# A change to a kernel

A Trainium2 kernel in raw Bass. Each change is traced through the code before it is run; then its result is given, and at the end why.

## The inputs

From the reference program:

~~~python
kernel_name = 'mk_macaron_d1_jaxref_r4_1d1b89'
~~~

The reference program's inputs, by name, type and shape:

~~~text
L0_attn_x: float32 [4, 1024, 256]
L0_attn_Wq: float32 [256, 256]
L0_attn_Wk: float32 [256, 256]
L0_attn_Wv: float32 [256, 256]
L0_attn_Wa: float32 [256, 512]
L0_attn_Wg: float32 [256, 256]
L0_attn_Wo: float32 [256, 256]
L0_attn_ln1_scale: float32 [256]
L0_attn_ln1_bias: float32 [256]
L0_attn_W1: float32 [256, 1024]
L0_attn_b1: float32 [1024]
L0_attn_W2: float32 [1024, 256]
L0_attn_b2: float32 [256]
L0_attn_ln2_scale: float32 [256]
L0_attn_ln2_bias: float32 [256]
L0_ffn_gate_w: float32 [256, 8]
L0_ffn_gate_b: float32 [8]
L0_ffn_w1: float32 [8, 256, 1024]
L0_ffn_b1: float32 [8, 1024]
L0_ffn_w2: float32 [8, 1024, 256]
L0_ffn_b2: float32 [8, 256]
~~~

## The kernel

This version passes the check below. Parts that the changes do not touch are left out, as marked.

~~~python
from contextlib import ExitStack
import concourse.bass as bass
from concourse import mybir
F32 = mybir.dt.float32
F32R = mybir.dt.float32r
BF16 = mybir.dt.bfloat16
I32 = mybir.dt.int32
ALU = mybir.AluOpType
ACT = mybir.ActivationFunctionType
AX = mybir.AxisListType.X
P = 128
BATCH, SEQ, D, F = 4, 1024, 256, 1024
N = BATCH * SEQ
NE, CAP = 8, 160
SLOTS = NE * CAP
KD, KF = D // P, F // P
NT = N // P
BT = 512
JT = BT // P
NB = N // BT
XB = 2
FIRST_FULL, LAST_FULL = 2, 5
RB = 4
ST = SLOTS // P
# ... lines 25 to 31 stand in the diff
GE = 4
NG = NE // GE
GT = GE * CAP // P
GS = GE * CAP
QT = 2
QW = QT * P
RE, IM, KK, VV, GG, QQ = range(6)
NPR = 6
WE = KD * F + KF * D
TWO_PI = 6.2831845
HALF_PI = 1.5707963
TURN = 0.15915494309189535
SIGN = -2147483648
TINY = 1e-30
LN_EPS, LN_EPS_IN = 1e-6, 1e-5
BIG = 8192.0
FIRST_STEPS = (
    (0, "load_z", 0), (0, "z_stats", 0), (1, "load_z", 0), (2, "load_z", 0), (0, "z_norm", 0), (0, "z_turn", 0),
# ... lines 50 to 70 left out
STEPS = (
# ... lines 72 to 75 left out
    (-2, "gelu", 6), (-2, "logits", 0), (-1, "wo", 0), (0, "project", 5), (-2, "split", 6), (-2, "down", 1),
# ... lines 77 to 85 left out
    (-2, "logits", 1), (3, "load_z", 0), (1, "project", 2), (1, "read", 2), (-1, "out_norm", 0), (-1, "up", 4),
)
LAST_STEPS = (
# ... lines 89 to 92 left out
    (-5, "gelu", 6), (-5, "logits", 0), (-4, "wo", 0), (-3, "project", 5), (-5, "split", 6), (-5, "down", 1),
# ... lines 94 to 102 left out
    (-4, "out_stats", 0), (-4, "mix_split", 1), (-5, "logits", 1), (-2, "project", 2), (-2, "read", 2),
# ... lines 104 to 107 left out
    (-3, "gated", 1), (-4, "gelu", 6), (-4, "logits", 0), (-3, "wo", 0), (-2, "project", 5), (-4, "split", 6),
# ... lines 109 to 117 left out
    (-4, "logits", 1), (-1, "project", 2), (-1, "read", 2), (-3, "out_norm", 0), (-3, "up", 4), (-3, "up", 5),
# ... lines 119 to 121 left out
    (-2, "gated", 0), (-1, "read", 4), (-1, "fold", 4), (-2, "gated", 1), (-3, "gelu", 6), (-3, "logits", 0),
# ... lines 123 to 130 left out
    (-1, "turns", 0), (-2, "out_stats", 0), (-2, "mix_split", 1), (-3, "logits", 1), (-2, "out_norm", 0),
    (-1, "busy", 4), (-2, "up", 4), (-2, "up", 5), (-1, "turned_back", 0), (-1, "scan", 0), (-1, "scan", 1), (-2, "gelu", 4),
    (-2, "gelu", 5), (-2, "split", 4), (-1, "rotate", 0), (-2, "next_turn", 0), (-1, "back", 0), (-2, "split", 5),
    (-2, "up", 6), (-2, "up", 7), (-1, "gated", 0), (-1, "gated", 1), (-2, "gelu", 6), (-2, "logits", 0),
    (-1, "busy", 27), (-1, "wo", 0), (-2, "split", 6), (-2, "down", 1), (-2, "gelu", 7), (-2, "split", 7), (-1, "mix_stats", 0),
    (-1, "choose", 0), (-1, "mix_norm", 0), (-1, "mix_turn", 0), (-2, "out_stats", 1), (-1, "wo", 1),
    (-1, "mix_split", 0), (-1, "up", 0), (-1, "up", 1), (-2, "out_norm", 1), (-1, "gelu", 0), (-1, "gelu", 1),
    (-1, "split", 0), (-1, "split", 1), (-1, "up", 2), (-1, "up", 3), (-1, "gelu", 2), (-1, "split", 2),
    (-1, "gelu", 3), (-1, "split", 3), (-1, "count", 0), (-1, "mix_stats", 1), (-1, "place", 0),
    (-2, "next_turn", 1), (-1, "down", 0), (-1, "mix_norm", 1), (-1, "mix_turn", 1), (-1, "out_stats", 0),
    (-1, "mix_split", 1), (-2, "logits", 1), (-1, "out_norm", 0), (-1, "busy", -7), (-1, "up", 4), (-1, "up", 5), (-1, "gelu", 4),
    (-1, "gelu", 5), (-1, "split", 4), (-1, "next_turn", 0), (-1, "split", 5), (-1, "hot", 0), (-1, "up", 6),
    (-1, "up", 7), (-1, "gelu", 6), (-1, "logits", 0), (-1, "split", 6), (-1, "down", 1), (-1, "list_tokens", 0),
    (-1, "busy", -7), (-1, "gelu", 7), (-1, "split", 7), (-1, "rows", 0), (-1, "out_stats", 1),
    (-1, "out_norm", 1), (-1, "next_turn", 1), (-1, "logits", 1),
    (-1, "list_rows", 0),
# ... lines 147 to 154 left out
    def after(self, n=None):
# ... lines 156 to 186 left out
        self.scattered = scattered
def norm_rows(nc, out, x, mean, rstd):
    return nc.vector.tensor_scalar(out, x, mean, rstd, ALU.subtract, ALU.mult)
def macaron_kernel(nc, x, wq, wk, wv, wa, wg, wo, ln1_s, ln1_b, w1, b1, w2, b2, ln2_s, ln2_b,
                   gate_w, gate_b, ew1, eb1, ew2, eb2, out):
    x_mid = nc.dram_tensor("x_mid", [N, D], F32, kind="Internal").ap()
    z_mid = nc.dram_tensor("z_mid", [N, D], F32, kind="Internal").ap()
    xf = x.rearrange("b s d -> (b s) d")
    outf = out.rearrange("b s d -> (b s) d")
    ctx = ExitStack()
    with ctx:
        def sb(name, shape, dt, c=ctx):
            return c.enter_context(nc.sbuf_tensor(name, shape, dt))
        cst = dict(
            ident=sb("ident", [P, P], F32),
            iota_p=sb("iota_p", [P, P, CT], BF16),
            before_m1=sb("before_m1", [P, P], BF16),
            ones=sb("ones", [P, P], F32), ones_h=sb("ones_h", [P, P], BF16),
# ... lines 205 to 211 stand in the diff
            b1t=sb("b1t", [P, NE * KF], F32), b2t=sb("b2t", [P, NE * KD], F32),
            eps_in=sb("eps_in", [P, ST], F32), eps_ln=sb("eps_ln", [P, ST], F32),
            minus_half=sb("minus_half", [P, ST], F32),
            logits=sb("logits", [P, NT, NE], F32),
            ln1s=sb("ln1s", [P, KD], F32), ln1b=sb("ln1b", [P, KD], F32), b1=sb("b1_t", [P, KF], F32),
        )
        w_in_h, w_in_l = sb("w_in_h", [P, KD, NPR * D], F32R), sb("w_in_l", [P, KD, NPR * D], F32R)
        wo_f = sb("wo_f", [P, KD, D], F32)
        w1_h, w1_l = sb("w1_h", [P, KD, F], F32R), sb("w1_l", [P, KD, F], F32R)
        w2_h, w2_l = sb("w2_h", [P, KF, D], F32R), sb("w2_l", [P, KF, D], F32R)
        ring0 = sb("ring0", [P, WE], F32)
        dense = dict(w_in_h=w_in_h, w_in_l=w_in_l, wo_f=wo_f, w1_h=w1_h, w1_l=w1_l,
                     w2_h=w2_h, w2_l=w2_l)
        dense_src = (wa, wk, wv, wg, wq, wo, w1, w2)
        bank = [ctx.enter_context(nc.psum_tensor(f"bank{k}", [P, 512], F32)) for k in range(8)]
        sems, sems_first = ctx.enter_context(Semaphores(nc)), Semaphores(nc)
        block = ctx.enter_context(nc.Block())
        first = expert_half(nc, 0, sems_first, xf, x_mid, xf, (ln1_s, ln1_b, b1), bank, cst, ring0, gate_w, gate_b, ew1,
                            eb1, ew2, eb2, dense, dense_src)
        block.sync(first.sync)
        block.gpsimd(first.gpsimd)
        block.scalar(first.scalar)
        @block.vector
        def _(v):
            for _ in first.vector(v):
                pass
        @block.tensor
        def _(pe):
            for _ in first.tensor(pe):
                pass
        def second():
            return expert_half(nc, 1, sems, outf, outf, None, None, bank, cst, ring0, gate_w, gate_b, ew1, eb1, ew2,
                               eb2, None, None)
        attention(nc, x_mid, z_mid, outf, bank, cst, dense, ring0, ew1, ew2, w1, b2, ln1_b, ln2_s, ln2_b, block, sems,
                  sems_first, first.scattered, second)
def expert_half(nc, turn, sems, src, dst, copy_from, norms, bank, cst, ring0, gate_w, gate_b, ew1, eb1, ew2, eb2,
                     dense, dense_src):
    first = turn == 0
    with ExitStack() as ctx:
        def sb(name, shape, dt):
            return ctx.enter_context(nc.sbuf_tensor(f"{name}_{turn}", shape, dt))
# ... lines 253 to 257 left out
        mask, seen = sb("mask", [P, NT * NE], BF16), sb("seen", [P, NT * NE], BF16)
        top, best, base, pos, late, tile_f, total, prob = [sb(f"r1{k}", [P, NT], F32) for k in range(8)]
# ... lines 260 to 263 left out
        val_gate = sb("val_gate", [P, NT, 3, ST], BF16)
        if not first:
            sb("live", [P, LIVE], F32)
        hot = sb("hot", [P, NT * P], BF16)
        val_tok = sb("val_tok", [P, NT, 2, ST], BF16)
        val_row = xo[:].rearrange("p a d -> p (a d)")[:, 0:NT * 6 * ST // 2].bitcast(BF16).rearrange(
            "p (t v a) -> p t v a", v=6, a=ST)
        part = sb("part", [P, NT, NPART], BF16)
        warm = sb("warm", [P, 2], F32)
        scratch = eot[:].rearrange("p k n -> p (k n)")
        shifted_l, exp_l, top_l, pos_l = [scratch[:, k * NT * NE:(k + 1) * NT * NE] for k in range(4)]
        row_f = sb("row_f", [P, NT], BF16)
        slot_i, tile_i = [sb(f"r1i{k}", [P, NT], I32) for k in range(2)]
        rest = [sb(f"rest{k}", [P, NT, 2], F32) for k in range(2)]
        grest = [sb(f"grest{k}", [P, NT], F32) for k in range(2)]
        hot_a = scratch[:, 4 * NT * NE:4 * NT * NE + NT * ST // 2].bitcast(BF16).rearrange("p (t a) -> p t a", a=ST)
        routes, rows = ROUTES[turn], ROWS[turn]
        def groups(ts):
            return [(t, min(t + CT, ts[1])) for t in range(*ts, CT)]
        route_groups = [g for ts in routes for g in groups(ts)]
        row_groups = [g for ts in rows for g in groups(ts)]
        group_of = {t: g for g in route_groups for t in range(*g)}
        def hot_group(g):
            return hot[:, g[0] * P:g[1] * P].rearrange("p (r t) -> p r t", t=g[1] - g[0])
        def by_tile(t, ts):
            return by_expert(t, ts).rearrange("p e t -> p t e")
# ... lines 290 to 295 stand in the diff
        empty, ids = sb("empty", [P, ST], F32), sb("ids", [P, ST], F32)
        idx_g, idx_s = sb("idx_g", [P, ST], I32), sb("idx_s", [P, ST], I32)
        if first:
            st = sb("st", [P, 2 * JT, 6], F32)
            gate_wide = sb("gate_wide", [P, KD, 2 * NB * NE // 2 - NE], F32)
            lgt = [xg[:].rearrange("p a d -> p (a d)")[:, k * P:(k + 1) * P] for k in range(2)]
            xc = [sb(f"xc{k}", [P, JT, D], F32) for k in range(RB)]
            xc += [ring[GE - 1][:, k * JT * D:(k + 1) * JT * D].rearrange("p (j d) -> p j d", j=JT) for k in range(NB - RB)]
            xt = [hid[:, k].rearrange("p m n -> p (m n)")[:, 0:KD * BT].rearrange("p (k n) -> p k n", k=KD)
                  for k in range(2)]
        made, ones_made, ident_made = sem("made"), sem("ones_made"), sem("ident_made")
        ln1_in = sem("ln1_in")
        wo_in = sem("wo_in")
        gp_in = sem("gp_in")
        x_in = [sem(f"x_in{k}") for k in range(NB)]
        stored = sem("stored")
        w_in = [sem(f"w_in{k}") for k in range(GE)]
        raw_in = [sem(f"raw_in{k}") for k in range(RB)]
# ... lines 314 to 317 left out
        var_ready, rstd_ready = sem("var_ready"), sem("rstd_ready")
        tp_ready, xt_ready, gated, raw_lg, back_ready = (sem("tp_ready"), sem("xt_ready"), sem("gated"), sem("raw_lg"),
                                                         sem("back_ready"))
# ... lines 321 to 336 left out
        def slots(e):
            return slice(e % GE * CAP, (e % GE + 1) * CAP)
        def tiles_done(e):
            return (e + 1) * CAP // P
        def expert_steps():
            for a in TURN_IN[0]:
                yield "turn_in", a
            yield "up", 0
            yield "list_gates", 0
            for e in range(1, NE):
                if e == 1:
                    for a in TURN_IN[1]:
                        yield "turn_in", a
                yield "up", e
                if e == 1:
                    for a in TURN_IN[2]:
                        yield "turn_in", a
                yield "down", e - 1
                if e > 1:
                    for a in range(tiles_done(e - 3) if e > 2 else 0, tiles_done(e - 2)):
                        yield "turn_out", a
            yield "down", NE - 1
            for a in range(tiles_done(NE - 3) + 1, ST):
                yield "turn_out", a
# ... lines 361 to 364 left out
        def raw_pieces():
            hi, lo = dense["w_in_h"], dense["w_in_l"]
            wa, wk, wv, wg, wq, wo, w1, w2 = dense_src
            for half in range(2):
                c = slice(half * D, (half + 1) * D)
                yield wa[:, c].rearrange("(k p) n -> p k n", p=P), hi[:, :, c], lo[:, :, c]
            for at, w in ((KK, wk), (VV, wv), (GG, wg), (QQ, wq)):
                c = slice(at * D, (at + 1) * D)
                yield w.rearrange("(k p) n -> p k n", p=P), hi[:, :, c], lo[:, :, c]
            for part in range(2):
                c = slice(part * F // 2, (part + 1) * F // 2)
                yield w1[:, c].rearrange("(k p) n -> p k n", p=P), dense["w1_h"][:, :, c], dense["w1_l"][:, :, c]
            for part in range(2):
                c = slice(part * KF // 2, (part + 1) * KF // 2)
                yield (w2[part * F // 2:(part + 1) * F // 2, :].rearrange("(k p) n -> p k n", p=P),
                       dense["w2_h"][:, c, :], dense["w2_l"][:, c, :])
        pieces = list(raw_pieces()) if first else []
# ... lines 382 to 390 left out
        def sync_program(sp):
            if first:
                ln1_s, ln1_b, b1 = norms
                for n in range(NB):
# ... lines 395 to 401 left out
            if first:
# ... lines 403 to 405 left out
            for e in range(NE):
# ... lines 407 to 409 left out
                if first and e == GE - 1:
                    sp.wait_ge(tp_ready, NB * KD)
                    sp.wait_ge(var_ready, NB)
                    sp.wait_ge(stored, 16 * NB)
# ... lines 414 to 417 left out
                if first and e == GE - 1:
# ... lines 419 to 422 left out
                if first and e == GE:
                    raw_loads(sp, RB + 2, len(pieces))
        def gpsimd_program(pool):
            own = Chain(pool, gps)
            nc.gpsimd.memset(warm[:], 0.5).then_inc(warm_in, 1)
            if first:
                def put(t, pattern, base=0, rows=0):
                    own.step(nc.gpsimd.iota(t, pattern=pattern, base=base, channel_multiplier=rows,
                                            allow_small_or_imprecise_dtypes=True))
                nc.gpsimd.memset(cst["ones_h"][:], 1.0).then_inc(ones_made, 1)
                own.link(nc.gpsimd.memset(cst["ident"][:], 0.0))
                nc.gpsimd.affine_select(out=cst["ident"][:], in_=cst["ident"][:], compare_op=ALU.not_equal,
# ... lines 435 to 437 left out
                for t in cst["not_first"].values():
# ... lines 439 to 445 left out
                put(cst["tok"][:, :, 0], [[P, NT]])
                put(cst["tok"][:, :, 1], [[0, NT]], rows=1)
# ... lines 448 to 450 left out
                for t in cst["not_first"].values():
                    own.step(nc.gpsimd.memset(t[:, :, 0:1], 0.0))
                own.after()
                nc.gpsimd.memset(warm[:, 0:1], 0.5).then_inc(made, 1)
                put(cst["iota_p"][:], [[1, P], [0, CT]])
                own.after()
                nc.gpsimd.memset(warm[:, 0:1], 0.5).then_inc(made, 1)
                for n in range(NB):
                    rs = cst["mean_rstd"][:, n * JT:(n + 1) * JT, 1]
                    pool.wait_ge(var_ready, n + 1)
                    own.link(nc.gpsimd.tensor_tensor(rs, rs, cst["eps_in"][:, 0:JT], ALU.add))
                    nc.gpsimd.tensor_tensor(rs, rs, cst["minus_half"][:, 0:JT], ALU.pow).then_inc(rstd_ready, 1)
# ... lines 463 to 467 left out
            if first:
                pool.wait_ge(stored, 16 * NB)
# ... lines 470 to 475 left out
                    oob_is_err=False).then_inc(scattered[a % GT], 16)
            for k in range(GT):
                pool.wait_ge(scattered[k], 16 * NG)
        def vector_program(v):
            own = Chain(v, dve)
            V = nc.vector
            def row_stats(n):
                v.wait_ge(x_in[n], 16)
                at = n % 2 * JT
                for t in range(JT):
                    own.step(V.bn_stats(st[:, at + t, :], xc[n][:, t, :]))
                own.after()
                for t in range(JT):
                    ins = V.bn_aggr(cst["mean_rstd"][:, n * JT + t, :], st[:, at + t, :])
                    if t < JT - 1:
                        own.step(ins)
                ins.then_inc(var_ready, 1)
            def small(c, nt):
# ... lines 494 to 508 stand in the diff
                c, nt = slice(*ts), ts[1] - ts[0]
                lg = cst["logits"][:, c, :]
                own.link(V.reduce_max(top[:, c], lg, AX))
                V.tensor_tensor(by_expert(shifted_l, ts), lg.rearrange("p t e -> p e t"), over(top[:, c], nt),
                                ALU.subtract).then_inc(shifted, 1)
                v.wait_ge(shifted, b + 1)
                own.link(V.scalar_tensor_tensor(by_expert(top_l, ts), by_expert(shifted_l, ts), 0.0,
                                                cst["desc"][:].unsqueeze(2).to_broadcast([P, NE, nt]), ALU.is_equal,
                                                ALU.mult))
                own.link(V.reduce_max(best[:, c], by_tile(top_l, ts), AX))
                own.link(V.tensor_tensor(by_expert(mask, ts), by_expert(top_l, ts), over(best[:, c], nt), ALU.is_equal))
                e = slice(ts[0] * NE, ts[1] * NE)
                V.tensor_tensor_scan(seen[:, e], cst["not_first"][nt][:].rearrange("p e t -> p (e t)"), mask[:, e], 0.0, ALU.mult,
                                     ALU.add).then_inc(seen_ready, 1)
                own.step(V.tensor_scalar(base[:, c], best[:, c], -float(CAP), float(NE * CAP), ALU.mult, ALU.add))
            def place(b, ts):
                c, nt = slice(*ts), ts[1] - ts[0]
                v.wait_ge(count_ready, b + 1)
                own.link(V.tensor_tensor(by_expert(pos_l, ts), by_expert(mask, ts), by_expert(count_bank[b], ts), ALU.mult))
                own.link(V.reduce_sum(pos[:, c], by_tile(pos_l, ts), AX))
                own.step(V.tensor_scalar(late[:, c], pos[:, c], float(CAP), BIG, ALU.is_ge, ALU.mult))
                own.link(V.tensor_tensor(slot_i[:, c], pos[:, c], base[:, c], ALU.add))
                own.link(V.tensor_scalar(tile_i[:, c], slot_i[:, c], 7, None, ALU.logical_shift_right))
                own.step(V.tensor_tensor(tile_f[:, c], tile_i[:, c], late[:, c], ALU.add))
                own.link(V.scalar_tensor_tensor(row_f[:, c], tile_i[:, c], -float(P), slot_i[:, c], ALU.mult, ALU.add))
                own.link(V.tensor_tensor(hot_a[:, c, :], cst["tile_no"][:].unsqueeze(1).to_broadcast([P, nt, ST]),
                                         tile_f[:, c].unsqueeze(2).to_broadcast([P, nt, ST]), ALU.is_equal))
                own.step(V.tensor_tensor(val_tok[:, c, :, :], hot_a[:, c, :].unsqueeze(2).to_broadcast([P, nt, 2, ST]),
                                         cst["tok"][:, c, :].unsqueeze(3).to_broadcast([P, nt, 2, ST]), ALU.mult))
            def make_hot(b, ts):
                if first:
                    v.wait_ge(made, 2)
                for g in groups(ts):
                    n = g[1] - g[0]
                    V.tensor_tensor(hot_group(g), cst["iota_p"][:, :, 0:n],
                                    row_f[:, g[0]:g[1]].unsqueeze(1).to_broadcast([P, P, n]),
                                    ALU.is_equal).then_inc(hot_ready, 1)
            def make_rows(ts):
                for g in groups(ts):
                    val_parts(val_row, g, slice(0, 6)).then_inc(row_val, 1)
# ... lines 549 to 558 left out
            def val_parts(out, ts, parts):
                c, n = slice(*ts), parts.stop - parts.start
# ... lines 561 to 563 left out
            def row_split(ts):
                c = slice(*ts)
                pr = part[:, c, 0:6].rearrange("p t (q k) -> p t q k", k=3)
                three_parts([pr[:, :, :, k] for k in range(3)], cst["mean_rstd"][:, c, :], [r[:, c, :] for r in rest])
            def gate_split():
                v.wait_ge(exped, len(routes))
                for ts in routes:
                    own.step(V.reduce_sum(total[:, slice(*ts)], by_tile(exp_l, ts), AX))
                own.after()
                own.link(V.reciprocal(prob[:], total[:]))
                three_parts([part[:, :, 6 + k] for k in range(3)], prob[:], [r[:] for r in grest])
                val_parts(val_gate, (0, NT), slice(6, 9)).then_inc(gate_val, 1)
            if first:
                row_stats(0)
                v.wait_ge(made, 1)
                v.wait_ge(bt_ready, 1)
                own.step(V.tensor_copy(cst["b1t"][:], bank[4][:, 0:NE * KF]))
                V.tensor_copy(cst["b2t"][:], bank[4][:, NE * KF:NE * (KF + KD)]).then_inc(bt_done, 1)
                v.wait_ge(sum_ready, 1)
                zeros = NB // 2 * NE - NE
                own.link(V.scalar_tensor_tensor(cst["gate_c"][:], bank[5][:, 0:NE].unsqueeze(1).to_broadcast([P, KD, NE]),
                                                -1.0 / D, cst["gate_w"][:], ALU.mult, ALU.add))
# ... lines 586 to 592 stand in the diff
                yield
            place(0, routes[0])
# ... lines 595 to 618 stand in the diff
            def gather_norm(a):
                v.wait_ge(xg_in[a], 16)
                if a >= XB:
                    v.wait_ge(gtp_ready, a - XB + 1)
                norm_rows(nc, xn[:, a % XB, :], xg[:, a, :], mr[:, a, 0:1], mr[:, a, 1:2]).then_inc(gxn_ready, 1)
            for a in TURN_IN[0]:
                gather_norm(a)
            gate_split()
            for a in range(TURN_IN[1][0], ST):
                gather_norm(a)
            v.wait_ge(gates_listed, 1)
            own.link(V.reduce_sum(gate[:], bank[5][:, 0:3 * ST].rearrange("p (k a) -> p a k", a=ST), AX))
            own.link(V.tensor_scalar(empty[:], gate[:], 0.0, BIG, ALU.is_equal, ALU.mult))
            own.step(V.tensor_scalar(gate[:], gate[:], 0.5, None, ALU.mult))
            own.after()
            V.tensor_tensor(idx_s[:], ids[:], empty[:], ALU.add).then_inc(idx_s_ready, 1)
            if first:
                v.wait_ge(wo_in, 16)
            if first:
# ... lines 638 to 643 left out
            for a in range(ST):
# ... lines 645 to 647 left out
                V.scalar_tensor_tensor(xo[:, a % GT, :], bank[6 + a % 2][:, 0:D], gate[:, a:a + 1], xg[:, a, :],
                                       ALU.mult, ALU.add).then_inc(xo_ready, 1)
        def scalar_program(act):
            S = nc.scalar
            if first:
                def raw_logits(b):
                    act.wait_ge(gated, b + 1)
                    S.activation(lgt[b], bank[2 + 4 * b][:, 0:P], ACT.Copy).then_inc(raw_lg, 1)
                for n in range(NB):
# ... lines 657 to 659 left out
                    for d in range(KD):
                        act.wait_ge(tp_ready, KD * n + d + 1)
                        S.activation(xt[n % 2][:, d, :], bank[4 * (n % 2) + d][:], ACT.Copy).then_inc(xt_ready, 1)
                    if n == NB // 2:
                        raw_logits(0)
                raw_logits(1)
            for b, ts in enumerate(routes):
                act.wait_ge(shifted, b + 1)
                e = slice(ts[0] * NE, ts[1] * NE)
# ... lines 669 to 671 left out
            def turn_in(a):
                act.wait_ge(gtp_ready, a + 1)
                S.activation(xdt[:, :, a * P:(a + 1) * P],
                             bank[6 + a % 2][:, 0:KD * P].rearrange("p (k n) -> p k n", k=KD),
                             ACT.Copy).then_inc(xdt_ready, 1)
            def up(e):
                for m in range(KF):
                    b = m % 4
                    act.wait_ge(up_ready[b], 2 * e + m // 4 + 1)
                    S.activation(hid[:, e % 2, m, :], bank[b][:, 0:CAP], ACT.Gelu_apprx_tanh,
                                 bias=cst["b1t"][:, e * KF + m:e * KF + m + 1]).then_inc(gelu_done[b], 1)
            def down(e):
                if e >= GE:
                    act.wait_ge(otp_ready, -(-(e - GE + 1) * CAP // P))
                for d in range(KD):
                    act.wait_ge(down_ready, e * KD + d + 1)
                    S.activation(eot[:, d, slots(e)], bank[4 + d][:, 0:CAP], ACT.Identity,
# ... lines 689 to 693 left out
        def tensor_program(pe):
            T = nc.tensor
            ident = cst["ident"]
            if first:
                def row_turn(n):
# ... lines 699 to 701 left out
                    if n == 1:
                        pe.wait_ge(gate_ready, 1)
                    for d in range(KD):
                        for j in range(JT):
                            ins = T.transpose(bank[4 * (n % 2) + d][:, j * P:(j + 1) * P],
                                              xc[n][:, j, d * P:(d + 1) * P], ident[:])
                        ins.then_inc(tp_ready, 1)
                def row_gate(n):
                    b, i = divmod(n, NB // 2)
                    pe.wait_ge(xt_ready, KD * (n + 1))
                    at = (NB // 2 - 1 - i) * NE
                    for k in range(KD):
                        for j in range(JT):
                            rows = slice(j * NB // 2 * NE, (j + 1) * NB // 2 * NE)
                            ins = T.matmul(bank[2 + 4 * b][rows, 0:P], gate_wide[:, k, at:at + NB // 2 * NE],
                                           xt[n % 2][:, k, j * P:(j + 1) * P], start=i == 0 and k == 0,
                                           stop=i == NB // 2 - 1 and k == KD - 1)
                    if i == NB // 2 - 1:
# ... lines 720 to 726 stand in the diff
                out = count_bank[b][:, ts[0] * NE:ts[1] * NE]
                T.matmul(out, cst["before_m1"][:], mask[:, ts[0] * NE:ts[1] * NE], start=True, stop=False)
                for e in routes[:b]:
                    T.matmul(out, cst["ones_h"][:], by_tile(seen, e)[:, e[1] - e[0] - 1, :].unsqueeze(2).to_broadcast(
                        [P, NE, nt]), start=False, stop=False)
                T.matmul(out, cst["ones_h"][:], seen[:, ts[0] * NE:ts[1] * NE], start=False,
                         stop=True).then_inc(count_ready, 1)
            def keep_busy(n):
                for _ in range(n):
                    T.matmul(spare_bank[:], cst["ones_h"][:],
                             cst["iota_p"][:, 0:BT // CT, :].rearrange("p a b -> p (a b)"), start=True, stop=True)
            def hot_of(t):
                return hot_group(group_of[t])[:, :, t - group_of[t][0]]
            def listed(ts, out, val, parts, ready, done):
                for t in range(*ts):
                    for k, g in enumerate(parts):
                        if t == g[0]:
                            pe.wait_ge(ready, k + 1)
                    ins = T.matmul(out, hot_of(t), val(t), start=t == 0, stop=t == NT - 1)
                if ts[1] == NT:
                    ins.then_inc(done, 1)
            def list_tokens(ts):
                listed(ts, tok_bank[:, 0:2 * ST], lambda t: val_tok[:, t, :, :].rearrange("p v a -> p (v a)"),
                       route_groups, hot_ready, list_ready)
            def list_rows(ts):
                listed(ts, row_bank[:, 0:6 * ST], lambda t: val_row[:, t, :, :].rearrange("p v a -> p (v a)"),
                       row_groups, row_val, rows_listed)
            def list_gates():
                pe.wait_ge(gate_val, 1)
                for t in range(NT):
                    ins = T.matmul(bank[5][:, 0:3 * ST], hot_of(t),
                                   val_gate[:, t, :, :].rearrange("p v a -> p (v a)"), start=t == 0, stop=t == NT - 1)
                ins.then_inc(gates_listed, 1)
            if first:
                pe.wait_ge(ones_made, 1)
                for _ in range(36):
                    T.matmul(bank[3][:, 0:P], cst["ones_h"][:], cst["ones_h"][:], start=True, stop=True)
                pe.wait_ge(ident_made, 1)
                row_turn(0)
                pe.wait_ge(made, 1)
                pe.wait_ge(gp_in, 64)
                T.transpose(bank[4][:, 0:NE * KF], cst["eb"][:], ident[0:NE * KF, 0:NE * KF])
                T.transpose(bank[4][:, NE * KF:NE * (KF + KD)], cst["eb2r"][:],
                            ident[0:NE * KD, 0:NE * KD]).then_inc(bt_ready, 1)
                for k in range(KD):
                    ins = T.matmul(bank[5][:, 0:NE], cst["ones"][:], cst["gate_w"][:, k, :], start=k == 0, stop=k == KD - 1)
                ins.then_inc(sum_ready, 1)
                pe.wait_ge(bt_done, 1)
                for n in range(1, NB):
                    row_turn(n)
# ... lines 777 to 793 stand in the diff
                list_tokens(routes[0])
                yield
                list_rows(rows[0])
                yield
                keep_busy(1)
                count(1, routes[1])
                keep_busy(10)
                list_tokens(routes[1])
                keep_busy(4)
                list_rows(rows[1])
            keep_busy(5)
            def turn_in(a):
                pe.wait_ge(gxn_ready, a + 1)
                if a >= 2:
                    pe.wait_ge(xdt_ready, a - 1)
                if a == 0:
                    pe.wait_ge(rows_listed, 1)
                for d in range(KD):
                    ins = T.transpose(bank[6 + a % 2][:, d * P:(d + 1) * P], xn[:, a % XB, d * P:(d + 1) * P],
                                      ident[:])
                ins.then_inc(gtp_ready, 1)
            def up(e):
# ... lines 816 to 818 left out
                for m in range(KF):
# ... lines 820 to 822 left out
                    for k in range(KD):
                        ins = T.matmul(bank[b][:, 0:CAP], w1_of(s)[:, k, m * P:(m + 1) * P],
                                       xdt[:, k, e * CAP:(e + 1) * CAP], start=k == 0, stop=k == KD - 1)
                    ins.then_inc(up_ready[b], 1)
            def down(e):
# ... lines 828 to 833 left out
                for d in range(KD):
                    for m in range(KF):
                        ins = T.matmul(bank[4 + d][:, 0:CAP], w2_of(e % GE)[:, m, d * P:(d + 1) * P],
# ... lines 837 to 840 left out
            def turn_out(a):
# ... lines 842 to 846 left out
                c = slice(a % GT * P, (a % GT + 1) * P)
                for d in range(KD):
                    ins = T.transpose(bank[6 + a % 2][:, d * P:(d + 1) * P], eot[:, d, c], ident[:])
# ... lines 850 to 854 left out
def attention(nc, x_mid, z_mid, outf, bank, cst, dense, ring0, ew1, ew2, w1, b2, ln1_b, ln2_s, ln2_b, block, sems,
              sems_first, scattered, second):
    with ExitStack() as ctx:
        def sb(name, shape, dt=F32):
            return ctx.enter_context(nc.sbuf_tensor(name, shape, dt))
# ... lines 860 to 863 left out
        ident = cst["ident"]
# ... lines 865 to 894 left out
        proj = bank[0:2]
        upb = bank[2:4]
        turn_n, turn_x, o_attn, o_ffn = bank[4:8]
# ... lines 898 to 927 left out
        def tiles(b, q):
            return slice(b.n * JT + q * QT, b.n * JT + (q + 1) * QT)
        def is_first(b):
            return isinstance(b.i, int) and b.c == 0
        def run(eng, do, own, per):
# ... lines 933 to 941 left out
            for k, name, j in LAST_STEPS:
                if name in do:
                    at = Block(0, NB + k)
                    do[name](at, j)
        @block.gpsimd
        def _(pool):
# ... lines 948 to 957 left out
            def power(rs, mv, eps, n, done, shift=None):
                own.step(G.tensor_tensor(rs[:], mv[:, :, 1], cst[eps][:, 0:n], ALU.add))
# ... lines 960 to 962 left out
                ins = G.tensor_tensor(rs[:], rs[:], cst["minus_half"][:, 0:n], ALU.pow)
                if shift is not None:
                    own.link(ins)
                    ins = G.tensor_tensor(shift[:], shift[:], rs[:], ALU.mult)
# ... lines 967 to 970 left out
            def z_norm(b, j):
                rows = z_mid[bass.ds(b.n * BT, BT), :].rearrange("(j p) d -> p j d", p=P)
                pool.wait_ge(z_ready, JT * (b.n + 1))
                pool.dma_start(rows, zb[b.par][:]).then_inc(z_stored[b.par], 16)
# ... lines 975 to 988 left out
            def out_norm(b, q):
                rows = outf[bass.ds(b.n * BT + q * QW, QW), :].rearrange("(j p) d -> p j d", p=P)
                pool.wait_ge(x_ready, 2 * b.n + (q + 1))
                pool.dma_start(rows, xo[:]).then_inc(o_stored, 16)
                pool.wait_ge(var[2], 2 * b.n + (q + 1))
                power(cst["mean_rstd"][:, tiles(b, q), 1], cst["mean_rstd"][:, tiles(b, q), :], "eps_in", QT, rstd[2])
            run(pool, dict(z_stats=z_stats, z_norm=z_norm, mix_stats=mix_stats, mix_norm=mix_norm,
                           out_stats=out_stats, out_norm=out_norm), own, 2 * (3 + 2 * (3 + 1 + 3)))
            pool.wait_ge(o_stored, 16 * 2 * NB)
            for k in range(2):
                pool.wait_ge(z_stored[k], 16 * NB // 2)
# ... lines 1000 to 1003 left out
        def _(sp):
            def load_z(b, j):
                rows = x_mid[bass.ds(b.n * BT, BT), :].rearrange("(j p) d -> p j d", p=P)
# ... lines 1007 to 1015 left out
                else:
                    sp.dma_start(zb[b.par][:], rows).then_inc(z_in[b.par], 16)
# ... lines 1018 to 1034 left out
            sp.wait_ge(yg_done, 2 * NB)
            last.sync(sp)
        @block.vector
        def _(v):
# ... lines 1039 to 1070 left out
            def z_low(b, j):
                if is_first(b):
# ... lines 1073 to 1075 left out
                    own.step(V.tensor_copy(ident_r[:], ident[:]))
# ... lines 1077 to 1118 left out
            def phase(b, j):
                for h in range(KD):
                    first = 0.0 if b.par == 0 else carry[:, h, 0:1]
                    v.wait_ge(angle, b.n * 2 + (h + 1))
                    V.tensor_tensor_scan(td[:, h, :], tb[:, h, :], tb[:, h, :], first, ALU.add,
# ... lines 1124 to 1143 left out
            def scan(b, part):
# ... lines 1145 to 1147 left out
                for h in hs:
                    first = 0.0 if b.par == 0 else carry[:, h, 1 + part:2 + part]
                    own.step(V.tensor_tensor_scan(out[:, h, :], tg[:, h, :], src[:, h, :], first, ALU.mult, ALU.add))
# ... lines 1151 to 1187 left out
            def split(b, j):
                q, m = divmod(j, KF // 2)
                v.wait_ge(gelu_done[m % 2], b.n * 4 + (2 * q + m // 2 + 1))
                pair = slice(2 * m, 2 * m + 2)
# ... lines 1192 to 1207 left out
            def out_norm(b, q):
# ... lines 1209 to 1220 left out
                stats(lambda t: xo[:, t, :], stq[2], cst["mean_rstd"][:, tiles(b, q), :], QT, var[2])
            def logits(b, q):
# ... lines 1223 to 1225 left out
                for t in range(QT):
                    no = b.n * JT + q * QT + t
                    ins = V.scalar_tensor_tensor(cst["logits"][:, no, :], turn_x[:, t * NE:(t + 1) * NE],
                                                 cst["mean_rstd"][:, no, 1:2], cst["gate_b"][:], ALU.mult, ALU.add)
# ... lines 1230 to 1233 left out
            def choose(b, j):
                v.wait_ge(lgq_done, 2 * (NB - 1) - (1 if EARLY < (NB - 1) * JT else 0))
                next(half)
# ... lines 1237 to 1240 left out
            run(v, dict(choose=choose, place=half_step, hot=half_step, rows=half_step, z_stats=z_stats, z_norm=z_norm, z_low=z_low, fold=fold, size=size,
                        denominator=denominator, tangent=tangent, phase=phase, turns=whole, gate=gate,
                        turned_back=turned_back, scan=scan, rotate=rotate, gated=gated, mix_stats=mix_stats, mix_split=mix_split,
                        split=split, out_stats=out_stats, out_norm=out_norm, logits=logits),
                own, 2 * (per_block + 2 * per_quarter) + 3)
            v.wait_ge(lgq_done, 2 * NB)
# ... lines 1247 to 1249 left out
        def _(act):
# ... lines 1251 to 1253 left out
            def norm_rows_act(out, x, rs, shift, n, done, each=False):
                for t in range(n):
                    ins = S.activation(out[:, t, :], x[:, t, :], ACT.Identity, scale=rs[:, t:t + 1],
# ... lines 1257 to 1361 left out
        def _(pe):
            T = nc.tensor
            def split_matmul(out, left, right, start, stop):
                T.matmul(out, left[0], right[0], start=start, stop=False)
                T.matmul(out, left[0], right[1], start=False, stop=False)
                return T.matmul(out, left[1], right[0], start=False, stop=stop)
            def keep_busy(n, to):
                for _ in range(n):
                    T.matmul(to[:], cst["ones_h"][:], cst["iota_p"][:, 0:BT // CT, :].rearrange("p a b -> p (a b)"),
                             start=True, stop=True)
            keep_busy(30, upb[0])
            pe.wait_ge(par_ready, 1)
            def z_turn(b, j):
                if is_first(b):
                    pe.wait_ge(z_tile[0], 16)
                    keep_busy(16, upb[0])
                    for k in range(KD):
                        for t in range(JT):
                            if k == 0:
                                pe.wait_ge(z_ready, t + 1)
                            ins = T.transpose(proj[k][:, t * P:(t + 1) * P], zb[0][:, t, k * P:(k + 1) * P], ident[:])
# ... lines 1383 to 1386 left out
                for t in range(JT):
                    pe.wait_ge(z_ready, JT * b.n + t + 1)
                    for k in range(KD):
                        ins = T.transpose(proj[k][:, t * P:(t + 1) * P], zb[b.par][:, t, k * P:(k + 1) * P], ident[:])
                        if t == JT - 1:
                            ins.then_inc(proj_ready[k], 1)
            def busy(b, n):
                if b.n < NB // 2:
                    keep_busy(n, upb[0])
                elif n < 0:
                    pe.wait_ge(proj_read[1], NB * 7)
                    keep_busy(-n, proj[1])
                else:
                    pe.wait_ge(proj_read[0], NB * 7)
                    keep_busy(n, proj[0])
            def project(b, j):
                h, i = divmod(j, 3)
                for n in range(2):
                    wait(pe, proj_read[n], b.n * 7 + (1 + 3 * h + i))
                    c = slice((2 * i + n) * D + h * P, (2 * i + n) * D + (h + 1) * P)
# ... lines 1407 to 1412 left out
            def hidden_bias():
                pe.wait_ge(w1_in, 16)
                for m in range(KF):
                    for k in range(KD):
                        ins = T.matmul(o_ffn[:, m:m + 1], w1_raw[:, k, m * P:(m + 1) * P], cst["ln1b"][:, k:k + 1],
                                       start=k == 0, stop=k == KD - 1)
                ins.then_inc(b1_ready, 1)
            def wo(b, q):
                quarter_no = b.n * 2 + q
                if is_first(b) and q == 0:
                    hidden_bias()
                    keep_busy(18, o_attn)
                pe.wait_ge(yg_done, b.n * 2 + 2)
                wait(pe, o_attn_read, quarter_no)
                for t in range(QT):
                    c = slice((q * QT + t) * P, (q * QT + t + 1) * P)
                    for k in range(KD):
                        ins = T.matmul(o_attn[:, t * D:(t + 1) * D], yo[:, k, c], wo_f[:, k, :], start=k == 0,
                                       stop=k == KD - 1)
                ins.then_inc(wo_ready, 1)
            def mix_turn(b, q):
# ... lines 1434 to 1436 left out
                for k in range(KD):
                    for t in range(QT):
                        ins = T.transpose(turn_n[:, k * QW + t * P:k * QW + (t + 1) * P], vn[:, t, k * P:(k + 1) * P],
                                          ident[:])
                ins.then_inc(nt_ready, 1)
            def up(b, j):
# ... lines 1443 to 1446 left out
                for t in range(2):
                    c = slice((2 * m + t) * P, (2 * m + t + 1) * P)
# ... lines 1449 to 1452 left out
            def down(b, q):
# ... lines 1454 to 1457 left out
                for t in range(QT):
                    c = slice(t * P, (t + 1) * P)
# ... lines 1460 to 1464 left out
[:, m, c], ht_l[:, m, c]), (w2_h[:, m, :], w2_l[:, m, :]), m == 0, False)
                    T.matmul(o, ones_r[:], b2_hl[:], start=False, stop=False)
                    for k in range(KD):
                        part = o[:, k * P:(k + 1) * P]
                        T.matmul(part, yt_h[q][:, k, c], ident_r[:], start=False, stop=False)
                        ins = T.matmul(part, yt_l[:, k, c], ident_r[:], start=False, stop=k == KD - 1)
                ins.then_inc(down_ready, 1)
            def next_turn(b, q):
# ... lines 1473 to 1475 left out
                for k in range(KD):
                    for t in range(QT):
                        ins = T.transpose(turn_x[:, k * QW + t * P:k * QW + (t + 1) * P], xo[:, t, k * P:(k + 1) * P],
                                          ident[:])
                ins.then_inc(x3t_ready, 1)
            def logits(b, q):
                pe.wait_ge(x3t_done, b.n * 2 + (q + 1))
                for t in range(QT):
                    for k in range(KD):
                        ins = T.matmul(turn_x[:, t * NE:(t + 1) * NE], x3t[:, k, t * P:(t + 1) * P],
# ... lines 1486 to 1490 left out
            run(pe, dict(z_turn=z_turn, busy=busy, project=project, wo=wo, mix_turn=mix_turn, up=up, down=down,
                         next_turn=next_turn, logits=logits, count=half_step, list_tokens=half_step,
                         list_rows=half_step), Chain(pe, actc), 0)
# ... lines 1494 to 1513 left out
~~~

## The check

Each version is built for the chip and then run in the instruction-level simulator with its race detector on. The run must end, and the outputs must be finite and agree with the reference within bounds. A version can fail by a data race, a semaphore race, a deadlock, NaN or inf, wrong values, a read of memory that it has not written, or a refusal by the build. The simulator fills memory that was never written with NaN and refuses most reads of bytes that still belong to an earlier tile. The race detector takes semaphore waits and drains, with what follows from them, as order. Queue order serves between TensorE's matmuls and transposes, except in the row-tile case below; on another engine it does not order a compute instruction's write after an earlier compute instruction's read, whatever the distance. It also counts as data races, when nothing orders them, two engines on one PSUM bank and 32-partition quadrant, reads included; two matmuls from different row tiles of one tiling mode into one bank and quadrant; and two Pool instructions in which different Q7 cores both read or both write the same 16 partitions, the cores being counted from each operand's start partition. A wait on an engine's compute instruction covers its earlier compute instructions. Most reads of SBUF or PSUM bytes last written under another tensor's name are refused, padding included.

## Change 1, to the kernel above

~~~diff
--- before.py
+++ after.py
@@ -25,7 +25,7 @@
 TURN_IN = (range(0, 2), range(2, 5), range(5, ST))
 EARLY = NT - 6
 LIVE = 4576
-ROUTES = (((0, NT // 2), (NT // 2, NT)), ((0, EARLY), (EARLY, NT)))
+ROUTES = (((0, NT),), ((0, EARLY), (EARLY, NT)))
 ROWS = ROUTES
 NPART = 9
 CT = NT // 2
@@ -205,7 +205,7 @@
             desc=sb("desc", [P, NE], F32),
             tile_no=sb("tile_no", [P, ST], F32),
             tok=sb("tok", [P, NT, 2], BF16),
-            not_first={n: sb(f"not_first{n}", [P, NE, n], F32) for n in (NT // 2, EARLY, NT - EARLY)},
+            not_first={n: sb(f"not_first{n}", [P, NE, n], F32) for n in (NT, EARLY, NT - EARLY)},
             mean_rstd=sb("mean_rstd", [P, NT, 2], F32), gate_c=sb("gate_c", [P, KD, NE], F32),
             gate_w=sb("gate_w_sb", [P, KD, NE], F32), gate_b=sb("gate_b_sb", [P, NE], F32),
             eb=sb("eb", [NE * KF, P], F32), eb2r=sb("eb2r", [NE * KD, P], F32),
@@ -290,6 +290,7 @@
         def by_expert(t, ts):
             return t[:, ts[0] * NE:ts[1] * NE].rearrange("p (e t) -> p e t", e=NE)
         tok_bank, row_bank, spare_bank = (bank[2], bank[0], bank[1]) if first else (bank[0], bank[1], bank[2])
+        back_bank = [bank[7], bank[2]]
         count_bank = [bank[3] if first else bank[0], bank[3]]
         gate = sb("gate", [P, ST], F32)
         mr = sb("mr", [P, ST, 2], F32)
@@ -494,15 +495,16 @@
                 return cst[c][:].unsqueeze(1).to_broadcast([P, nt, NE])
             def over(t, nt):
                 return t.unsqueeze(1).to_broadcast([P, NE, nt])
-            def row_logits(b, ts):
-                nb = len(range(*ts)) // JT
-                v.wait_ge(rstd_ready, ts[1] // JT)
+            def row_logits(b):
+                nb = NB // 2
+                c = slice(b * nb * JT, (b + 1) * nb * JT)
+                v.wait_ge(rstd_ready, (b + 1) * nb)
                 v.wait_ge(back_ready, b + 1)
-                lg = cst["logits"][:, slice(*ts), :]
-                rs = cst["mean_rstd"][:, slice(*ts), 1].rearrange("p (n j) -> p n j", j=JT)
+                lg = cst["logits"][:, c, :]
+                rs = cst["mean_rstd"][:, c, 1].rearrange("p (n j) -> p n j", j=JT)
                 own.link(V.tensor_tensor(
                     lg.rearrange("p (n j) e -> p n j e", j=JT),
-                    bank[7][:, b * P:(b + 1) * P].rearrange("p (j n e) -> p n j e", j=JT, e=NE),
+                    back_bank[b][:, 0:P].rearrange("p (j n e) -> p n j e", j=JT, e=NE),
                     rs.unsqueeze(3).to_broadcast([P, nb, JT, NE]), ALU.mult))
                 own.link(V.tensor_tensor(lg, lg, small("gate_b", nb * JT), ALU.add))
             def choose(b, ts):
@@ -586,7 +588,8 @@
                 V.tensor_copy(gate_wide[:, :, zeros:zeros + NE], cst["gate_c"][:]).then_inc(gate_ready, 1)
                 for n in range(1, NB):
                     row_stats(n)
-                row_logits(0, routes[0])
+                row_logits(0)
+                row_logits(1)
                 choose(0, routes[0])
             else:
                 choose(0, routes[0])
@@ -595,24 +598,16 @@
             yield
             make_hot(0, routes[0])
             yield
-            if routes[0] in rows:
-                row_split(routes[0])
+            row_split(routes[0])
+            if not first:
                 make_rows(routes[0])
-            yield
-            if first:
-                row_logits(1, routes[1])
-            choose(1, routes[1])
-            place(1, routes[1])
-            make_hot(1, routes[1])
-            if routes[1] in rows:
+                yield
+                choose(1, routes[1])
+                place(1, routes[1])
+                make_hot(1, routes[1])
                 row_split(routes[1])
-            for ts in rows:
-                if ts not in routes:
-                    row_split(ts)
             list_ids()
-            for ts in rows:
-                if ts not in routes[:-1]:
-                    make_rows(ts)
+            make_rows(routes[-1])
             v.wait_ge(rows_listed, 1)
             own.link(V.reduce_sum(mr[:], row_bank[:, 0:6 * ST].rearrange("p (q k a) -> p a q k", k=3, a=ST),
                                   AX))
@@ -720,7 +715,7 @@
                         ins.then_inc(gated, 1)
                 def row_back(b):
                     pe.wait_ge(raw_lg, b + 1)
-                    T.transpose(bank[7][:, b * P:(b + 1) * P], lgt[b], ident[:]).then_inc(back_ready, 1)
+                    T.transpose(back_bank[b][:, 0:P], lgt[b], ident[:]).then_inc(back_ready, 1)
             def count(b, ts):
                 pe.wait_ge(seen_ready, b + 1)
                 nt = ts[1] - ts[0]
@@ -777,17 +772,15 @@
                     if n == NB // 2 + 1:
                         row_back(0)
                     row_gate(n - 1)
-                    if n == NB - 2:
-                        count(0, routes[0])
                 row_gate(NB - 1)
                 row_back(1)
+                pe.wait_ge(made, 2)
+                keep_busy(14)
+                count(0, routes[0])
+                keep_busy(18)
                 list_tokens(routes[0])
+                keep_busy(10)
                 list_rows(rows[0])
-                count(1, routes[1])
-                keep_busy(14)
-                list_tokens(routes[1])
-                keep_busy(10)
-                list_rows(rows[1])
             else:
                 count(0, routes[0])
                 yield
~~~

### Trace

1. Hunks in order.
 - `ROUTES[0]` becomes `((0, NT),)`, so `ROWS[0]` does too. The first half has one route of 32 tiles and the second keeps (0,26),(26,32).
 - `not_first` keys change from 16, 26, 6 to 32, 26, 6. The F32 tile grows from 16·8·4 to 32·8·4 bytes, +512 per partition.
 - `back_bank = [bank[7], bank[2]]` is new.
 - `row_logits(b)` always covers 16 tiles and reads `back_bank[b][:, 0:P]`.
 - Vector, first half: both `row_logits` calls come before `choose(0)`.
 - Vector, later: the second route runs only when not first, and `make_rows(routes[-1])` follows `list_ids()`.
 - PE `row_back` writes `back_bank[b]`.
 - PE main sequence: `count(0)` moves after `row_back(1)`, there is a new `pe.wait_ge(made, 2)`, three `keep_busy` calls, and the (1) calls are gone.

2. Shapes with ts=(0,32). `by_expert` takes columns 0:256 of `mask`, `seen`, `shifted_l`, `top_l` and `pos_l`, each 256 wide, viewed as 8×32. `cst["not_first"][nt]` with nt=32 exists as a key; the second half asks for 26 and 6, also present. Key 16 has no printed user left. The Pool loops run over `.values()`, and `memset(t[:, :, 0:1], 0.0)` reaches the new tile before `made`. `hot_a` ends at column 1024+160=1184 of `scratch`. `eot` holds KD·GS=1280 if it has the shape its uses imply.

3. Position values. The scan restarts at every t=0, so `seen` is an inclusive count per partition, at most 32, exact in bf16. `count(0)` adds `before_m1`·mask and ones·seen; `routes[:0]` is empty, so no carry from an earlier route is needed. Output is `bank[3][:, 0:256]`, 1 KiB of a 2 KiB bank. One group, start then stop. The numbers equal the former two-route sum.

4. Groups. `groups((0,32))` gives (0,16),(16,32), so `hot_group` still uses n=16 and `iota_p[:, :, 0:16]` fits CT=16. `hot_ready` reaches 2 and `row_val` reaches 2; `listed` waits for 1 at t=0 and 2 at t=16. The counts agree. `val_tok` for all 32 tiles is written in `place` before the first `hot_ready`, and a wait on a later Vector instruction covers it.

5. Does `row_logits` get its operands? For b=0: `rstd_ready` 4, `back_ready` 1, tiles 0:16. For b=1: 8, 2, tiles 16:32. The bank view (j n e) with j=4, e=8 gives n=4 from 128 columns, matching `nb`=4. Only one PSUM input is used, and the output is SBUF. `small("gate_b", 16)` matches `lg`. Each call ends in a link, and only then does `choose` read all 32 tiles.

6. Bank 2 under `row_back(1)`. Earlier users: `row_gate(0..3)` writes rows there, then ACT `raw_logits(0)` reads it and increments `raw_lg` to 1. PE waits `pe.wait_ge(raw_lg, 2)` before the transpose, which covers that ACT read. Vector reads bank 2 after `back_ready` 2. The next bank 2 writer is `list_tokens`, which waits `hot_ready` 1, issued by Vector after `row_logits(1)`. That closes both directions. Its t=0 matmul has start=True, so bits left by the transpose are cleared.

7. Bank 7. Could `row_back(1)` hit Vector's read of `row_logits(0)`? Formerly both halves shared bank 7; now b=1 lands in bank 2, so PE leaves bank 7 alone until `turn_in(1)`, which waits `gxn_ready`, later on Vector. No overlap.

8. `keep_busy(14)`, `(18)` and `(10)` write the whole of bank 1. Last reader of bank 1 is ACT for n=6, d=1. `row_gate(7)` waited `xt_ready` 16, the full total, so that read has finished. Operands `ones_h` and `iota_p`: `pe.wait_ge(made, 2)` stands in front, and Pool raises `made` to 2 only after `own.after()` past the iota. Vector reads bank 3 in `place(0)` while PE is in bank 1, a different bank.

9. Bank 3: the warm-up matmuls are PE writes in queue order before `count(0)`. Bank 0: `list_rows` comes after the same `xt_ready` 16, so ACT has left it.

10. Deadlock walk. PE reaches `row_back(1)` needing `raw_lg` 2; ACT needs `gated` 2, given in `row_gate(7)`. Then `count(0)` needs `seen_ready` 1 from `choose(0)`, which needs `back_ready` 2, already issued. Vector `place` needs `count_ready` 1. `list_tokens` needs `hot_ready` 2, with no PE dependency after count. `list_ids` stands before `make_rows`; its body is left out, but it can depend on the token list only, which PE issues before `list_rows`. `list_rows` then takes `row_val` 1, 2. No cycle.

11. Removed second round. ACT loops over `routes`, waits `shifted` 1, and `gate_split` waits `exped` for `len(routes)`=1; the increment line is left out, formerly one per route. `row_split((0,32))` reads `mean_rstd` of all tiles, after `rstd_ready` 8. `lgt[1]` lies in `xg`; gathers follow the token list, which PE issues after its transpose. The xc, `tp_ready` and `var_ready` chain is untouched.

12. Second half. Vector order is choose, place, hot, split and rows for route 0, yield, route 1, `list_ids`, `make_rows(routes[-1])`: the same instructions and the same yields. Attention's `half_step` count still matches. The first half is drained by a `for`, so its fewer yields do no harm.

13. Space, +512 bytes. Constants 10832 with the new tile, dense weights 59392, `ring0` 16384: 86608. First-half printed tensors come to 32416, xc's 16384 included. The rest comes from uses: three ring buffers 49152, `hid` 10240, `xg` 10240, `xo` 5120, `xdt` 10240, `eot` 5120, `xn` 2048, together 92160. Total is about 211184 against about 212,800 (about 208 KiB). In the second half `live` (18304) replaces 17024 of xc, `st` and `gate_wide`: about 212464, about 350 bytes free before padding. Padding the small tensors to 32 bytes would add about 300, still inside. The declarations of the inferred tensors and of attention are left out, so this total is an estimate that fits narrowly. `live` shifts together with whatever it shields.

14. Weighing. No printed line gives a race, a cycle or a wrong count. The riskiest new access is the transpose into bank 2, closed behind it by `raw_lg` 2 and ahead of it by `hot_ready` in `list_tokens`. What remains is the narrow SBUF margin, which would appear as a build refusal. The forecast is a pass.

Verdict before the run: it passes the check (chance of passing: 80 in 100).

### Result

The version passed the check. It also gave the right result on a Trainium2 chip.

## Why change 1 passed

A near version failed with a data race:

~~~text
PsumBankConflict: PSUM bank conflict (core 0): PE WRITE(bank7) and the earlier DVE READ(bank7) both use PSUM bank 7, partitions 0-31, and nothing orders them: the earlier instruction is DVE instruction #69 and engine PE is only synchronized with DVE instructions through #12.
Prior Instruction I-585 : DVE TensorTensor wait:S[back_ready_0]>=1 out=[dt.float32@logits_set:[[256, 128], [1, 128]]] in=[dt.float32@bank7_set:[[512, 128], [8, 4], [32, 4], [1, 8]], dt.float32@mean_rstd_set+1:[[64, 128], [2, 16], [0, 8]]] op=AluOpType.mult  update:S[dve_0]++1
[cut]
~~~

From that version to this one:

~~~diff
--- before.py
+++ after.py
@@ -291,4 +291,5 @@
             return t[:, ts[0] * NE:ts[1] * NE].rearrange("p (e t) -> p e t", e=NE)
         tok_bank, row_bank, spare_bank = (bank[2], bank[0], bank[1]) if first else (bank[0], bank[1], bank[2])
+        back_bank = [bank[7], bank[2]]
         count_bank = [bank[3] if first else bank[0], bank[3]]
         gate = sb("gate", [P, ST], F32)
@@ -504,5 +505,5 @@
                 own.link(V.tensor_tensor(
                     lg.rearrange("p (n j) e -> p n j e", j=JT),
-                    bank[7][:, b * P:(b + 1) * P].rearrange("p (j n e) -> p n j e", j=JT, e=NE),
+                    back_bank[b][:, 0:P].rearrange("p (j n e) -> p n j e", j=JT, e=NE),
                     rs.unsqueeze(3).to_broadcast([P, nb, JT, NE]), ALU.mult))
                 own.link(V.tensor_tensor(lg, lg, small("gate_b", nb * JT), ALU.add))
@@ -715,5 +716,5 @@
                 def row_back(b):
                     pe.wait_ge(raw_lg, b + 1)
-                    T.transpose(bank[7][:, b * P:(b + 1) * P], lgt[b], ident[:]).then_inc(back_ready, 1)
+                    T.transpose(back_bank[b][:, 0:P], lgt[b], ident[:]).then_inc(back_ready, 1)
             def count(b, ts):
                 pe.wait_ge(seen_ready, b + 1)
~~~

The change moves `count(0, routes[0])` behind `row_back(1)`. Before it, `count(0)` stood at `n == NB - 2`, and its `pe.wait_ge(seen_ready, b + 1)` followed `choose(0)`, hence also the Vector read in `row_logits(0)`. That wait protected bank 7 when `row_back(1)` wrote its second column range. Now `row_back(1)` waits only on `raw_lg` 2, an ACT increment that says nothing about Vector.

The near version still used `bank[7][:, b * P:(b + 1) * P]`. Its message names I-585, a DVE multiply waiting for `back_ready_0>=1` and reading `bank7_set` from its first column: `row_logits(0)`. The PE instruction is cut from the message, but the write is the transpose of `row_back(1)`: `row_back(0)` comes before the read, and the next printed PE write to bank 7, in `turn_in(1)`, waits for `gxn_ready`, which Vector raises after it. PE was synchronized with DVE only through #12, the read is #69. Disjoint columns do not help: the PSUM rule in the Trainium skill is by bank and 32-partition quadrant.

`back_bank = [bank[7], bank[2]]` removes the shared bank. Bank 2 was last read by ACT in `raw_logits(0)`, covered by `raw_lg` 2. Vector reads it after `back_ready` 2, and `list_tokens` writes it only after `hot_ready` 1, which Vector issues after that read. The later bank 7 write in `turn_in(1)` waits for `gxn_ready` 2, also after the Vector read.

The trace in hindsight. The forecast was right. Steps 6 and 7 decided it: the move to bank 2, with `raw_lg` 2 before the transpose and `hot_ready` after the read. Step 7 saw that the halves formerly shared bank 7, but the trace never listed the `seen_ready` wait that moving `count(0)` took from in front of `row_back(1)`.

Steps 10 and 11 rested on left-out lines for `list_ids` and the `exped` increment; the run shows no hang there. Step 13 inferred several declarations; its sums recount to 86608, 32416, 92160, 211184 and 212464, and the result settles that the kernel fits, not the exact margin.

To carry over. When a matmul group is moved past a transpose into PSUM, list the waits that move with it, and check by bank and quadrant, not by column, whether one of them ordered another engine's read before that transpose.
